# Four-layer pre-norm graph attention network over a dense adjacency matrix

A Trainium2 kernel in Tile, and a series of changes to it. Each change is traced through the code, then its result is given.

The kernel runs four attention layers on each batch: layers 0, 1 and 3 are single-head graph attention (`Gat`, or `FarGat` in the arm for large scores), and layer 2 is four-head dot-product attention (`Heads`). Two streams of batches are interleaved in `units`, so the pieces of the next unit's `begin` are issued between the `front` and `back` steps of the current one, and output work is put off through `later`. The transposed adjacency `edge_t` and the values `hv` stay in the `held` pool, while activations, scores and node features rotate through the tagged slots of `big`, with all eight PSUM banks in one tile `ps`. Layer 2 splits its features into a high and a low F32R part and sums four products per score. Tile orders the engines from the accesses to each tile, and a tile's slot passes on only after every access to its previous holder.

## The inputs

The reference program's inputs, by name, type and shape:

~~~text
x: float32 [8, 2048, 128]
adj: int32 [2048, 2048]
L0_gnn_W: float32 [128, 128]
L0_gnn_a: float32 [1, 256]
L1_gnn_W: float32 [128, 128]
L1_gnn_a: float32 [256]
L3_gnn_W: float32 [128, 128]
L3_gnn_a: float32 [256, 1]
L3_gnn_node_weights: float32 [2048]
L3_gnn_node_bias: float32 [2048]
L3_gnn_ln_gamma: float32 [128]
L3_gnn_ln_beta: float32 [128]
~~~

## The kernel

This version passes the check below.

~~~python
from contextlib import ExitStack
import concourse.bass as bass
import concourse.tile as tile
from concourse import mybir
from concourse._compat import with_exitstack
from concourse.masks import make_identity
F32 = mybir.dt.float32
F32R = mybir.dt.float32r
BF16 = mybir.dt.bfloat16
I32 = mybir.dt.int32
U8 = mybir.dt.uint8
AF = mybir.ActivationFunctionType
OP = mybir.AluOpType
PSUM = bass.MemoryType.PSUM
P = 128
HEADS = 4
HD = 32
HE = HD + 1
SLOPE = 0.2
EPS = 1e-5
L2_SHIFT = -64.0
FAR = 2.0**53
LIMIT = 60.0
@with_exitstack
def adj_preln_d4(ctx: ExitStack, tc: tile.TileContext, x, adj, w0, a0, w1, a1, w3, a3,
                 node_w, node_b, gamma, beta, out):
    nc = tc.nc
    B, N, C = x.shape
    NB = N // P
    HB = NB // 2
    NG = NB // 4
    CE = C + 1
    assert B % 2 == 0 and C == P and N == 2048 and HEADS * HD == C
    const = ctx.enter_context(tc.tile_pool(name="const", bufs=1))
    prep = ExitStack()
    pw = prep.enter_context(tc.tile_pool(name="pw", bufs=1, space=PSUM)).tile([P, 512], F32, name="pw")
    ident = const.tile([P, P], F32, name="ident")
    make_identity(nc, ident)
    ident_h = const.tile([P, P], BF16, name="ident_h")
    nc.vector.tensor_copy(ident_h, ident)
    shift = const.tile([P, 1], F32, name="shift")
    nc.vector.memset(shift, L2_SHIFT)
    neg_half = const.tile([P, NB], F32, name="neg_half")
    nc.vector.memset(neg_half, -0.5)
    ones = const.tile([P, P], F32, name="ones")
    nc.vector.memset(ones, 1.0)
    def load(src, shape, name):
        t = const.tile(shape, F32, name=name)
        nc.scalar.dma_start(out=t, in_=src)
        return t
    w0_sb = load(w0, [P, C], "w0_sb")
    w1_sb = load(w1, [P, C], "w1_sb")
    w3_sb = load(w3, [P, C], "w3_sb")
    a0_sb = load(a0.rearrange("o (t p) -> p (o t)", p=P), [P, 2], "a0_sb")
    a1_sb = load(a1.rearrange("(t p) -> p t", p=P), [P, 2], "a1_sb")
    a3_sb = load(a3.rearrange("(t p) o -> p (t o)", p=P), [P, 2], "a3_sb")
    nw_sb = load(node_w.rearrange("(n p) -> p n", p=P), [P, NB], "nw_sb")
    nb_sb = load(node_b.rearrange("(n p) -> p n", p=P), [P, NB], "nb_sb")
    gamma_col = load(gamma.rearrange("(p o) -> p o", o=1), [P, 1], "gamma_col")
    beta_col = load(beta.rearrange("(p o) -> p o", o=1), [P, 1], "beta_col")
    gamma_sb = load(gamma.partition_broadcast(P), [P, C], "gamma_sb")
    beta_sb = load(beta.partition_broadcast(P), [P, C], "beta_sb")
    def transposed(src, name):
        nc.tensor.transpose(pw[:, :P], src, ident)
        t = const.tile([P, P], F32, name=name)
        nc.vector.tensor_copy(t, pw[:, :P])
        return t
    def projected(w_io, w_oi, a_sb, name):
        rhs = const.tile([P, C + 2], F32, name=f"rhs{name}")
        nc.vector.tensor_copy(rhs[:, :C], w_io)
        nc.tensor.matmul(pw[:, :2], lhsT=w_oi, rhs=a_sb, start=True, stop=True)
        nc.vector.tensor_copy(rhs[:, C:], pw[:, :2])
        return rhs
    rhs0 = projected(transposed(w0_sb, "w0_t"), w0_sb, a0_sb, "0")
    rhs1 = projected(w1_sb, transposed(w1_sb, "w1_t"), a1_sb, "1")
    ga = const.tile([P, 4], F32, name="ga")
    nc.vector.tensor_mul(ga[:, 0:2], a3_sb, gamma_col.to_broadcast([P, 2]))
    nc.vector.tensor_mul(ga[:, 2:4], a3_sb, beta_col.to_broadcast([P, 2]))
    rhs3 = projected(w3_sb, transposed(w3_sb, "w3_t"), ga[:, 0:2], "3")
    nc.tensor.matmul(pw[:, :4], lhsT=ones, rhs=ga, start=True, stop=True)
    tot3 = const.tile([P, 4], F32, name="tot3")
    nc.vector.tensor_copy(tot3, pw[:, :4])
    nw1_sb = const.tile([P, NB], F32, name="nw1_sb")
    nc.vector.tensor_scalar(nw1_sb, nw_sb, 1.0, None, op0=OP.add)
    beta2_sb = const.tile([P, C], F32, name="beta2_sb")
    nc.vector.tensor_scalar(beta2_sb, beta_sb, 2.0, None, op0=OP.mult)
    sq = const.tile([P, 6], F32, name="sq")
    for k, t in enumerate((rhs0[:, C:], rhs1[:, C:], ga[:, 0:2])):
        nc.vector.tensor_mul(sq[:, k * 2:k * 2 + 2], t, t)
    nc.tensor.matmul(pw[:, :6], lhsT=ones, rhs=sq, start=True, stop=True)
    far = const.tile([P, 8], F32, name="far")
    nc.vector.tensor_scalar(far[:, :6], pw[:, :6], (LIMIT * 0.5) ** 2 / C, None, op0=OP.is_le)
    nc.vector.tensor_mul(far[:, 6:8], tot3[:, 2:4], tot3[:, 2:4])
    nc.vector.tensor_scalar(far[:, 6:8], far[:, 6:8], (LIMIT * 0.5) ** 2, None, op0=OP.is_le)
    near = const.tile([P, 2], F32, name="near")
    nc.vector.tensor_reduce(near[:, 0:1], far, axis=mybir.AxisListType.X, op=OP.min)
    near_i = const.tile([P, 1], I32, name="near_i")
    nc.vector.tensor_copy(near_i, near[:, 0:1])
    prep.close()
    def run(ctx, general):
        stat = ctx.enter_context(tc.tile_pool(name="stat", bufs=2))
        big = ctx.enter_context(tc.tile_pool(name="big", bufs=2))
        held = ctx.enter_context(tc.tile_pool(name="held", bufs=1))
        psum = ctx.enter_context(tc.tile_pool(name="psum", bufs=1, space=PSUM))
        ps = psum.tile([P, 8, 512], F32, name="ps")
        SCORES = (6, 4, 2)
        SUMS = ((5, 6, 7), (2, 1, 0))
        turn = [0]
        def score_banks():
            turn[0] = (turn[0] + 1) % 3
            return SCORES[turn[0]]
        def z_tile():
            return big.tile([P, N], F32, tag="z", name="z", bufs=3)
        def half_tile(name):
            return big.tile([P, HB, C], F32, tag=name, name=name)
        X = {}
        def load_x(b):
            X[b] = big.tile([P, NB, C], F32, tag="x", name="x")
            nc.sync.dma_start(out=X[b], in_=x[b].rearrange("(n p) c -> p n c", p=P))
        load_x(0)
        edge_t = held.tile([P, NB, N], U8, name="edge_t")
        for i in range(NB):
            raw = big.tile([P, N], I32, tag="z", name="raw", bufs=3)
            nc.sync.dma_start(out=raw, in_=adj[i * P:(i + 1) * P, :])
            edge = big.tile([P, N], BF16, tag="hw", name="edge")
            nc.vector.tensor_scalar(edge, raw, 0.0, None, op0=OP.is_gt)
            lo = (i % 3) * 2
            pv = ps[:, lo:lo + 2, :].rearrange("p b t -> p (b t)").bitcast(BF16)
            pv = pv.rearrange("p (k t) -> p k t", t=P)
            for k in range(NB):
                nc.tensor.transpose(pv[:, k, :], edge[:, k * P:(k + 1) * P], ident_h)
            nc.scalar.copy(edge_t[:, :, i * P:(i + 1) * P], pv)
        hv = held.tile([P, NB, HEADS, HE], F32, name="hv")
        nc.gpsimd.memset(hv[:, :, :, HD:HE], 1.0)
        def moments_part(st, mv, block, n0, n1):
            for n in range(n0, n1):
                nc.vector.bn_stats(out=st[:, n, :], in_=block(n))
                nc.vector.bn_aggr(out=mv[:, n, :], in_=st[:, n, :])
        def moments_end(mv, name):
            var = stat.tile([P, NB], F32, tag="var", name=f"var{name}")
            nc.vector.tensor_scalar(var, mv[:, :, 1], EPS, None, op0=OP.add)
            rstd = stat.tile([P, NB], F32, tag=f"rstd{name}", name=f"rstd{name}")
            nc.gpsimd.tensor_tensor(out=rstd, in0=var, in1=neg_half, op=OP.pow)
            nmr = stat.tile([P, NB], F32, tag=f"nmr{name}", name=f"nmr{name}")
            nc.vector.scalar_tensor_tensor(nmr, mv[:, :, 0], -1.0, rstd, op0=OP.mult, op1=OP.mult)
            return rstd, nmr
        class Unit:
            def __init__(self, b, layer):
                self.b, self.layer = b, layer
            def begin(self, banks):
                b, layer = self.b, self.layer
                out = []
                def first():
                    if b not in X:
                        load_x(b)
                    self.xb = X[b]
                    self.st = stat.tile([P, NB, 6], F32, tag="st", name="stx")
                    self.mv = stat.tile([P, NB, 2], F32, tag="mv", name="mvx")
                def stats(q):
                    moments_part(self.st, self.mv, lambda n: self.xb[:, n, :], q * 4, q * 4 + 4)
                def end():
                    self.rstd, self.nmr = moments_end(self.mv, "x")
                    self.hw = [None, None]
                    if layer == 2:
                        self.h_t = big.tile([P, N], F32R, tag="h_hi", name="h_hi", bufs=1)
                        self.l_t = big.tile([P, N], F32R, tag="h_lo", name="h_lo", bufs=1)
                    else:
                        self.h_t = big.tile([P, N], F32, tag="h_t", name="h_t", bufs=1)
                        self.y = big.tile([P, NB, CE], F32, tag="y", name="y")
                        self.cr = stat.tile([P, 2, NB], F32, tag="cr", name="cr")
                def rows(q):
                    half = q // 2
                    if q % 2 == 0:
                        self.hw[half] = half_tile("hw")
                    for k in range(4):
                        n = q * 4 + k
                        h = self.hw[half][:, q % 2 * 4 + k, :]
                        nc.scalar.activation(h, self.xb[:, n, :], AF.Relu,
                                             scale=self.rstd[:, n:n + 1], bias=self.nmr[:, n:n + 1])
                def scaled(q):
                    for k in range(4):
                        n = q * 4 + k
                        h = self.hw[q // 2][:, q % 2 * 4 + k, :]
                        nc.vector.tensor_scalar(h, h, nw1_sb[:, n:n + 1], nb_sb[:, n:n + 1],
                                                op0=OP.mult, op1=OP.add)
                def kept(half):
                    nc.vector.tensor_copy(
                        hv[:, half * HB:(half + 1) * HB, :, :HD],
                        self.hw[half].rearrange("p n (h d) -> p n h d", d=HD))
                def turned(half):
                    lo = banks()
                    pv = ps[:, lo:lo + 2, :]
                    pk = pv.rearrange("p b (k t) -> p (b k) t", t=P)
                    for k in range(HB):
                        nc.tensor.transpose(pk[:, k, :], self.hw[half][:, k, :], ident)
                    flat = pv.rearrange("p b t -> p (b t)")
                    sl = slice(half * N // 2, (half + 1) * N // 2)
                    nc.scalar.copy(self.h_t[:, sl], flat)
                    if layer == 2:
                        nc.vector.tensor_sub(self.l_t[:, sl], flat, self.h_t[:, sl].bitcast(F32))
                def project(q):
                    lo = banks()
                    pv = ps[:, lo:lo + 2, :].rearrange("p b (k c) -> p (b k) c", c=256)
                    rhs = {0: rhs0, 1: rhs1, 3: rhs3}[layer]
                    for k in range(4):
                        n = q * 4 + k
                        nc.tensor.matmul(pv[:, k, :C + 2], lhsT=self.h_t[:, n * P:(n + 1) * P],
                                         rhs=rhs, start=True, stop=True)
                    sl = slice(q * 4, q * 4 + 4)
                    if layer == 3:
                        if q == 0:
                            self.wh = big.tile([P, NB, C], F32, tag="wh", name="wh", bufs=1)
                            self.sraw = stat.tile([P, 2, NB], F32, tag="sraw", name="sraw")
                        nc.scalar.copy(self.wh[:, sl, :], pv[:, :, :C])
                        nc.vector.tensor_copy(self.sraw[:, :, sl],
                                              pv[:, :, C:C + 2].rearrange("p k c -> p c k"))
                        return
                    self.exps(pv[:, :, C], pv[:, :, C + 1], sl)
                    nc.vector.tensor_mul(self.y[:, sl, :C], pv[:, :, :C],
                                         self.y[:, sl, C:CE].to_broadcast([P, 4, C]))
                def norm_first():
                    self.st = stat.tile([P, NB, 6], F32, tag="st", name="sth")
                    self.mv = stat.tile([P, NB, 2], F32, tag="mv", name="mvh")
                def norm_stats(q):
                    moments_part(self.st, self.mv, lambda n: self.wh[:, n, :], q * 4, q * 4 + 4)
                def norm_end():
                    self.rstd3, self.nmr3 = rstd, nmr = moments_end(self.mv, "h")
                    s = stat.tile([P, 2, NB], F32, tag="s3", name="s3")
                    for k in range(2):
                        nc.vector.tensor_scalar(s[:, k, :], nmr, tot3[:, k:k + 1],
                                                tot3[:, 2 + k:3 + k], op0=OP.mult, op1=OP.add)
                        nc.vector.tensor_mul(self.sraw[:, k, :], self.sraw[:, k, :], rstd)
                    nc.vector.tensor_add(s, s, self.sraw)
                    self.exps(s[:, 0, :], s[:, 1, :], slice(0, NB))
                def normed(q):
                    for n in range(q * 4, q * 4 + 4):
                        nc.scalar.activation(self.wh[:, n, :], self.wh[:, n, :], AF.Identity,
                                             scale=self.rstd3[:, n:n + 1], bias=self.nmr3[:, n:n + 1])
                def weighted(q):
                    sl = slice(q * 4, q * 4 + 4)
                    nc.vector.tensor_mul(self.y[:, sl, :C], self.wh[:, sl, :],
                                         self.y[:, sl, C:CE].to_broadcast([P, 4, C]))
                def spread(half):
                    if half == 0:
                        self.r = big.tile([P, N], F32, tag="r", name="r")
                    which = 0 if general else 1
                    lo = banks()
                    pv = ps[:, lo:lo + 2, :]
                    pk = pv.rearrange("p b (k t) -> p (b k) t", t=P)
                    for k in range(HB):
                        n = half * HB + k
                        nc.tensor.transpose(pk[:, k, :], self.cr[:, which, n:n + 1].to_broadcast([P, P]), ident)
                    nc.scalar.copy(self.r[:, half * N // 2:(half + 1) * N // 2],
                                   pv.rearrange("p b t -> p (b t)"))
                def add(f, *a):
                    out.append(lambda: f(*a))
                add(first)
                for q in range(4):
                    add(stats, q)
                add(end)
                add(lambda: None)
                for q in range(3):
                    add(rows, q)
                    if layer == 3:
                        add(scaled, q)
                if layer == 2:
                    add(kept, 0)
                add(turned, 0)
                add(rows, 3)
                if layer == 3:
                    add(scaled, 3)
                add(lambda: None)
                if layer == 2:
                    add(kept, 1)
                add(turned, 1)
                if layer == 2:
                    return out
                for q in range(4):
                    add(project, q)
                if layer == 3:
                    add(norm_first)
                    for q in range(4):
                        add(norm_stats, q)
                    add(norm_end)
                    add(lambda: None)
                    for q in range(4):
                        add(normed, q)
                        if q:
                            add(weighted, q - 1)
                    add(weighted, 3)
                add(spread, 0)
                add(spread, 1)
                return out
            def exps(self, s1, s2, sl):
                if general:
                    nc.gpsimd.memset(self.y[:, sl, C], 1.0)
                    nc.scalar.mul(self.cr[:, 0, sl], s2, 1.0 / FAR)
                    nc.scalar.copy(self.cr[:, 1, sl], s1)
                    return
                nc.scalar.activation(self.y[:, sl, C], s2, AF.Exp, scale=SLOPE)
                nc.scalar.activation(self.cr[:, 0, sl], s2, AF.Exp, scale=1.0 - SLOPE)
                nc.scalar.activation(self.cr[:, 1, sl], s1, AF.Exp, scale=SLOPE - 1.0)
            def out_first(self, half, later):
                layer = self.layer
                xs = X[self.b][:, half * HB:(half + 1) * HB, :]
                r = stat.tile([P, HB], F32, tag="rs", name="rs")
                a = half_tile("oa") if layer != 1 else None
                e = half_tile("oe") if layer == 0 else None
                for g in range(3):
                    i0, i1 = g * 3, min(g * 3 + 3, HB)
                    acc = ps[:, SUMS[half][g], :(i1 - i0) * CE].rearrange("p (k c) -> p k c", c=CE)
                    nc.vector.reciprocal(r[:, i0:i1], acc[:, :, C])
                    for i in range(i0, i1):
                        o = acc[:, i - i0, :C]
                        if layer == 1:
                            nc.vector.scalar_tensor_tensor(xs[:, i, :], o, r[:, i:i + 1], xs[:, i, :],
                                                           op0=OP.mult, op1=OP.add)
                        elif layer == 0:
                            nc.scalar.activation(e[:, i, :], o, AF.Exp, scale=r[:, i:i + 1])
                            nc.scalar.activation(a[:, i, :], o, AF.Relu, scale=r[:, i:i + 1])
                        else:
                            nc.scalar.activation(a[:, i, :], o, AF.Copy, scale=r[:, i:i + 1])
                if layer == 0:
                    later(8.0, lambda: self.out_elu(xs, a, e))
                elif layer == 3:
                    later(6.0, lambda: self.out_norm(half, xs, a, later))
            def out_norm(self, half, xs, a, later):
                nc.vector.tensor_add(a, a, self.wh[:, half * HB:(half + 1) * HB, :])
                nc.vector.tensor_mul(a, a, gamma_sb[:, None, :].to_broadcast([P, HB, C]))
                nc.vector.tensor_add(a, a, beta2_sb[:, None, :].to_broadcast([P, HB, C]))
                e = half_tile("oe")
                nc.scalar.activation(e, a, AF.Exp)
                nc.scalar.activation(a, a, AF.Relu)
                def last():
                    self.out_elu(xs, a, e)
                    lo = half * HB * P
                    nc.sync.dma_start(
                        out=out[self.b, lo:lo + HB * P, :].rearrange("(n p) c -> p n c", p=P),
                        in_=xs)
                    if half == 1:
                        del X[self.b]
                later(6.0, last)
            def out_elu(self, xs, a, e):
                nc.vector.scalar_tensor_tensor(xs, e, 1.0, xs, op0=OP.min, op1=OP.add)
                nc.vector.scalar_tensor_tensor(xs, a, -1.0, xs, op0=OP.add, op1=OP.add)
        class Gat(Unit):
            steps = NB
            us = 4.0
            def front(self, s):
                half, jj = divmod(s, HB)
                z = z_tile().rearrange("p (j t) -> p j t", j=2)
                sl = slice(half * N // 2, (half + 1) * N // 2)
                for j in range(2):
                    jb = jj * 2 + j
                    nc.vector.scalar_tensor_tensor(z[:, j, :], self.r[:, sl],
                                                   self.cr[:, 0, jb:jb + 1], edge_t[:, jb, sl],
                                                   op0=OP.max, op1=OP.mult)
                self.z = getattr(self, "z", {})
                self.z[s] = z
            def back(self, s, later):
                half, jj = divmod(s, HB)
                z = self.z.pop(s)
                for j in range(2):
                    jb = jj * 2 + j
                    for i in range(HB):
                        k = i % 3
                        nc.tensor.matmul(ps[:, SUMS[half][i // 3], k * CE:(k + 1) * CE],
                                         lhsT=z[:, j, i * P:(i + 1) * P], rhs=self.y[:, jb, :],
                                         start=(jb == 0 and k == 0), stop=(jb == NB - 1),
                                         skip_group_check=True)
                if jj == HB - 1:
                    self.out_first(half, later)
        class FarGat(Unit):
            steps = NB
            us = 20.0
            def front(self, i):
                pass
            def back(self, i, later):
                raw = big.tile([P, N], I32, tag="z", name="raw", bufs=3)
                nc.sync.dma_start(out=raw, in_=adj[i * P:(i + 1) * P, :])
                none = z_tile()
                nc.vector.tensor_scalar(none, raw, 0.0, -1.0, op0=OP.is_le, op1=OP.mult)
                z = z_tile()
                top = stat.tile([P, 1], F32, tag="top", name="top")
                nc.vector.tensor_tensor_reduce(out=z, in0=self.r, in1=none, scale=FAR,
                                               scalar=-3.0e38, op0=OP.add, op1=OP.max, accum_out=top)
                s1 = self.cr[:, 1, i:i + 1]
                t = stat.tile([P, 4], F32, tag="t", name="t")
                nc.vector.tensor_add(t[:, 0:1], top, s1)
                nc.vector.scalar_tensor_tensor(t[:, 1:2], t[:, 0:1], SLOPE, t[:, 0:1],
                                               op0=OP.mult, op1=OP.max)
                nc.vector.tensor_sub(t[:, 2:3], s1, t[:, 1:2])
                nc.vector.scalar_tensor_tensor(t[:, 3:4], s1, SLOPE, t[:, 1:2],
                                               op0=OP.mult, op1=OP.subtract)
                nc.scalar.activation(none, z, AF.Exp, scale=SLOPE, bias=t[:, 3:4])
                nc.scalar.activation(z, z, AF.Exp, bias=t[:, 2:3])
                nc.vector.tensor_max(z, z, none)
                zt = none.rearrange("p (k t) -> p k t", t=P)
                for half in range(2):
                    pv = ps[:, 3:5, :]
                    pk = pv.rearrange("p b (k t) -> p (b k) t", t=P)
                    for k in range(HB):
                        lo = (half * HB + k) * P
                        nc.tensor.transpose(pk[:, k, :], z[:, lo:lo + P], ident)
                    nc.scalar.copy(none[:, half * N // 2:(half + 1) * N // 2],
                                   pv.rearrange("p b t -> p (b t)"))
                half, i = divmod(i, HB)
                k = i % 3
                for jb in range(NB):
                    nc.tensor.matmul(ps[:, SUMS[half][i // 3], k * CE:(k + 1) * CE],
                                     lhsT=zt[:, jb, :], rhs=self.y[:, jb, :],
                                     start=(jb == 0 and k == 0), stop=(jb == NB - 1),
                                     skip_group_check=True)
                if i == HB - 1:
                    self.out_first(half, later)
        class Heads(Unit):
            steps = NG * NB
            us = 2.7
            def front(self, s):
                g, jb = divmod(s, NB)
                z = z_tile().rearrange("p (h t) -> p h t", h=HEADS)
                ts, js = slice(g * 512, (g + 1) * 512), slice(jb * P, (jb + 1) * P)
                lo = [score_banks(), score_banks()]
                for lhs, rhs in ((0, 0), (0, 1), (1, 0), (1, 1)):
                    for h in range(HEADS):
                        rows = slice(h * HD, (h + 1) * HD)
                        nc.tensor.matmul(ps[:, lo[h // 2] + h % 2, :],
                                         lhsT=(self.h_t, self.l_t)[lhs][rows, js],
                                         rhs=(self.h_t, self.l_t)[rhs][rows, ts],
                                         start=lhs + rhs == 0, stop=lhs + rhs == 2,
                                         tile_position=(h * HD, 0))
                for pair in range(2):
                    nc.scalar.activation(z[:, pair * 2:pair * 2 + 2, :],
                                         ps[:, lo[pair]:lo[pair] + 2, :], AF.Exp, bias=shift)
                nc.vector.tensor_mul(z, z, edge_t[:, jb, None, ts].to_broadcast([P, HEADS, 512]))
                self.z = getattr(self, "z", {})
                self.z[s] = z
            def back(self, s, later):
                g, jb = divmod(s, NB)
                z = self.z.pop(s)
                for pair in range(2):
                    for h in range(2):
                        nc.tensor.matmul(ps[h * 64:h * 64 + HE, pair, :],
                                         lhsT=hv[:, jb, pair * 2 + h, :], rhs=z[:, pair * 2 + h, :],
                                         start=(jb == 0), stop=(jb == NB - 1))
                    if jb == NB - 1:
                        o_t = big.tile([P, 512], F32, tag="o_t", name="o_t")
                        nc.scalar.copy(o_t, ps[:, pair, :])
                        later(2.6, lambda o_t=o_t, pair=pair: self.out(g, pair, o_t))
            def out(self, g, pair, o_t):
                lo = score_banks()
                pv = ps[:, lo, :].rearrange("p (k e) -> p k e", k=4)
                for k in range(4):
                    nc.tensor.transpose(pv[:, k, :], o_t[:, k * P:(k + 1) * P], ident)
                pv = pv.rearrange("p k (h e) -> p k h e", h=2)
                r = stat.tile([P, 4, 2, 1], F32, tag="r2", name="r2")
                nc.vector.reciprocal(r, pv[:, :, :, HD:HE])
                o = big.tile([P, 4, 2, HD], F32, tag="o", name="o")
                nc.vector.tensor_mul(o, pv[:, :, :, :HD], r.to_broadcast([P, 4, 2, HD]))
                xs = X[self.b][:, g * 4:g * 4 + 4, pair * 64:(pair + 1) * 64]
                nc.vector.tensor_add(xs, xs, o.rearrange("p k h d -> p k (h d)"))
        streams = [[(Heads if layer == 2 else FarGat if general else Gat)(b, layer)
                    for b in range(k, B, 2) for layer in range(4)] for k in range(2)]
        units = [streams[0][0]]
        for n in range(len(streams[0])):
            units += streams[0][n + 1:n + 2] + streams[1][n:n + 1]
        waiting = []
        def later(us, f):
            waiting.append([us, f])
        def pass_time(us):
            for w in list(waiting):
                w[0] -= us
                if w[0] <= 0:
                    waiting.remove(w)
                    w[1]()
        def flush():
            while waiting:
                waiting.pop(0)[1]()
        AHEAD = 2
        for piece in units[0].begin(lambda: 3):
            piece()
        for n, u in enumerate(units):
            nxt = units[n + 1] if n + 1 < len(units) else None
            overlaps = nxt is not None and nxt.b != u.b
            pieces = []
            if overlaps:
                pieces = nxt.begin(score_banks if u.layer == 2 else (lambda: 3))
            total, done = len(pieces), 0
            room = u.steps - 4
            if n == 0:
                for s in range(AHEAD):
                    u.front(s)
            for s in range(u.steps):
                if s + AHEAD < u.steps:
                    u.front(s + AHEAD)
                elif overlaps and not (u.layer != 2 and nxt.layer == 2):
                    nxt.front(s + AHEAD - u.steps)
                elif overlaps and s == u.steps - 1:
                    turn[0] = 2
                    nxt.front(0)
                u.back(s, later)
                while done < total and done < total * (s + 1) / room:
                    pieces[done]()
                    done += 1
                pass_time(u.us)
            if overlaps and u.layer != 2 and nxt.layer == 2:
                nxt.front(1)
            if nxt is not None and not overlaps:
                flush()
                for piece in nxt.begin(score_banks if u.layer == 2 else (lambda: 3)):
                    piece()
                for s in range(AHEAD):
                    nxt.front(s)
        flush()
    ok = nc.values_load(near_i[0:1, 0:1], min_val=0, max_val=1)
    with tc.If(ok > 0) as arm:
        with ExitStack() as inner:
            run(inner, False)
    with arm.Else():
        with ExitStack() as inner:
            run(inner, True)
_INS = ["x", "adj", "L0_gnn_W", "L0_gnn_a", "L1_gnn_W", "L1_gnn_a", "L3_gnn_W", "L3_gnn_a",
        "L3_gnn_node_weights", "L3_gnn_node_bias", "L3_gnn_ln_gamma", "L3_gnn_ln_beta"]
def kernel(**inputs):
    import numpy as _np
    import concourse.bacc as _bacc
    from concourse.bass_utils import run_bass_kernel_spmd as _run
    nc = _bacc.Bacc("TRN2", target_bir_lowering=False, num_devices=1)
    arrays, args = {}, []
    for name in _INS:
        a = _np.ascontiguousarray(inputs[name])
        arrays[f"in_{name}_dram"] = a
        args.append(nc.dram_tensor(f"in_{name}_dram", a.shape, mybir.dt.from_np(a.dtype),
                                   kind="ExternalInput").ap())
    args.append(nc.dram_tensor("out_0_dram", inputs["x"].shape, F32, kind="ExternalOutput").ap())
    with tile.TileContext(nc) as tc:
        adj_preln_d4(tc, *args)
    r = _run(nc, [arrays], core_ids=[0])
    return r.results[0]["out_0_dram"]
~~~

## The check

Each version is built for the chip and then run in the instruction-level simulator with its race detector on. The run must end, and the outputs must be finite and agree with the reference within bounds. A version can fail by a data race (a PSUM bank conflict among them), a semaphore race, a deadlock, NaN or inf, wrong values, a read of memory that it has not written, or a refusal by the build. The simulator fills memory that was never written with NaN and refuses most reads of bytes that still belong to an earlier tile. Tile gives a tile its slot at its first write; tiles of one tag take their slots in the order in which the code first writes them, while other ready work may be reordered; a deadlock over slots is found when the kernel is built.

## Change 1, to the kernel above

~~~diff
--- before.py
+++ after.py
@@ -130,6 +130,8 @@
             for k in range(NB):
                 nc.tensor.transpose(pv[:, k, :], edge[:, k * P:(k + 1) * P], ident_h)
             nc.scalar.copy(edge_t[:, :, i * P:(i + 1) * P], pv)
+        hi_lo = held.tile([P, 2, N], F32R, name="hi_lo")
+        lo_hi = held.tile([P, 2, N], F32R, name="lo_hi")
         hv = held.tile([P, NB, HEADS, HE], F32, name="hv")
         nc.gpsimd.memset(hv[:, :, :, HD:HE], 1.0)
         def moments_part(st, mv, block, n0, n1):
@@ -162,8 +164,8 @@
                     self.rstd, self.nmr = moments_end(self.mv, "x")
                     self.hw = [None, None]
                     if layer == 2:
-                        self.h_t = big.tile([P, N], F32R, tag="h_hi", name="h_hi", bufs=1)
-                        self.l_t = big.tile([P, N], F32R, tag="h_lo", name="h_lo", bufs=1)
+                        self.h_t = big.tile([P, N], F32R, tag="h_t", name="h_hi", bufs=1)
+                        self.l_t = big.tile([P, N], F32R, tag="y", name="h_lo")
                     else:
                         self.h_t = big.tile([P, N], F32, tag="h_t", name="h_t", bufs=1)
                         self.y = big.tile([P, NB, CE], F32, tag="y", name="y")
@@ -198,6 +200,16 @@
                     nc.scalar.copy(self.h_t[:, sl], flat)
                     if layer == 2:
                         nc.vector.tensor_sub(self.l_t[:, sl], flat, self.h_t[:, sl].bitcast(F32))
+                def stacked():
+                    hi, lo = self.h_t.bitcast(F32), self.l_t.bitcast(F32)
+                    for head in range(HEADS):
+                        pair, at = head // 2, head % 2 * 64
+                        rows_ = slice(head * HD, (head + 1) * HD)
+                        for t, first_, second in ((hi_lo, hi, lo), (lo_hi, lo, hi)):
+                            tf = t.bitcast(F32)
+                            nc.sync.dma_start(out=tf[at:at + HD, pair, :], in_=first_[rows_, :])
+                            nc.sync.dma_start(out=tf[at + HD:at + 64, pair, :],
+                                              in_=second[rows_, :])
                 def project(q):
                     lo = banks()
                     pv = ps[:, lo:lo + 2, :].rearrange("p b (k c) -> p (b k) c", c=256)
@@ -515,6 +527,8 @@
     ok = nc.values_load(near_i[0:1, 0:1], min_val=0, max_val=1)
     with tc.If(ok > 0) as arm:
         with ExitStack() as inner:
+            inner.enter_context(tc.manual_schedule(engines={
+                mybir.EngineType.PE, mybir.EngineType.Activation, mybir.EngineType.DVE}))
             run(inner, False)
     with arm.Else():
         with ExitStack() as inner:
~~~

The change declares `hi_lo` and `lo_hi`, moves layer 2's `h_hi` and `h_lo` onto the tags `h_t` and `y`, defines `stacked` without queuing it, and puts PE, Activation and DVE under `manual_schedule` in the first arm. Two things are to be checked: whether the next unit's `h_t` can get its slot while `Heads.front` still reads `self.h_t`, and whether all pools fit in SBUF.

Layer 2 writes `self.h_t` under tag `h_t`, which has `bufs=1`. `stacked` is never queued, and `Heads.front` reads that tile in all 64 steps. After batch 0's layer 2 comes batch 1's layer 1, with 20 pieces spread over `room = 60`. Piece 10, `turned(0)`, is issued at `s = 30`, after `front(32)`. Its `nc.scalar.copy(self.h_t[:, sl], flat)` needs the one slot, which `h_hi` keeps until `front(63)` has read it.

Activation runs in program order, so the `Exp` calls of `front(33)` onwards stand behind that copy. PE's next write to the bank pair that `turned(0)` filled waits for the copy to read it, and fronts 34 to 63 lie behind that write. The copy waits for `front(63)`, and `front(63)` waits for the copy.

Space is no obstacle: about 8 KiB `const`, 2.5 `stat`, 118 `big` and 72.25 `held` make 201 of the 208 KiB usable (the Trainium skill, "SBUF — State Buffer"). From `B = 4` on, the two `x` slots close another circle, but only in batch 1's layer 2, which is issued later.

Verdict: it deadlocks.

Result: the version deadlocked.

~~~text
DeadlockException: Deadlock detected!
Tile x_4799 (needed by I-4800, InstDMACopy from kernel.py::119) is waiting for a slot of tag 'x' (without tag= or offset=, a tile's tag is its name) of pool 'big' (bufs=2); all of that tag's slots are held by x_1154, x_174.
Tile h_t_2491 (needed by I-2894, InstTensorCopy from kernel.py::200) is waiting for a slot of tag 'h_t' (without tag= or offset=, a tile's tag is its name) of pool 'big' (bufs=1); all of that tag's slots are held by h_hi_1711.
If the tiles on a line above must be live at the same time, raise bufs= for their tag or give some of them another tag.
  line 550, in kernel: with tile.TileContext(nc) as tc:
~~~

## Change 2, to the kernel above

~~~diff
--- before.py
+++ after.py
@@ -82,8 +82,7 @@
     nc.vector.tensor_copy(tot3, pw[:, :4])
     nw1_sb = const.tile([P, NB], F32, name="nw1_sb")
     nc.vector.tensor_scalar(nw1_sb, nw_sb, 1.0, None, op0=OP.add)
-    beta2_sb = const.tile([P, C], F32, name="beta2_sb")
-    nc.vector.tensor_scalar(beta2_sb, beta_sb, 2.0, None, op0=OP.mult)
+    nc.vector.tensor_scalar(beta_sb, beta_sb, 2.0, None, op0=OP.mult)
     sq = const.tile([P, 6], F32, name="sq")
     for k, t in enumerate((rhs0[:, C:], rhs1[:, C:], ga[:, 0:2])):
         nc.vector.tensor_mul(sq[:, k * 2:k * 2 + 2], t, t)
@@ -115,7 +114,7 @@
             return big.tile([P, HB, C], F32, tag=name, name=name)
         X = {}
         def load_x(b):
-            X[b] = big.tile([P, NB, C], F32, tag="x", name="x")
+            X[b] = big.tile([P, NB, C], F32, tag="x", name="x", bufs=3)
             nc.sync.dma_start(out=X[b], in_=x[b].rearrange("(n p) c -> p n c", p=P))
         load_x(0)
         edge_t = held.tile([P, NB, N], U8, name="edge_t")
@@ -130,6 +129,8 @@
             for k in range(NB):
                 nc.tensor.transpose(pv[:, k, :], edge[:, k * P:(k + 1) * P], ident_h)
             nc.scalar.copy(edge_t[:, :, i * P:(i + 1) * P], pv)
+        hi_lo = held.tile([P, 2, N], F32R, name="hi_lo")
+        lo_hi = held.tile([P, 2, N], F32R, name="lo_hi")
         hv = held.tile([P, NB, HEADS, HE], F32, name="hv")
         nc.gpsimd.memset(hv[:, :, :, HD:HE], 1.0)
         def moments_part(st, mv, block, n0, n1):
@@ -198,6 +199,16 @@
                     nc.scalar.copy(self.h_t[:, sl], flat)
                     if layer == 2:
                         nc.vector.tensor_sub(self.l_t[:, sl], flat, self.h_t[:, sl].bitcast(F32))
+                def stacked():
+                    hi, lo = self.h_t.bitcast(F32), self.l_t.bitcast(F32)
+                    for head in range(HEADS):
+                        pair, at = head // 2, head % 2 * 64
+                        rows_ = slice(head * HD, (head + 1) * HD)
+                        for t, first_, second in ((hi_lo, hi, lo), (lo_hi, lo, hi)):
+                            tf = t.bitcast(F32)
+                            nc.sync.dma_start(out=tf[at:at + HD, pair, :], in_=first_[rows_, :])
+                            nc.sync.dma_start(out=tf[at + HD:at + 64, pair, :],
+                                              in_=second[rows_, :])
                 def project(q):
                     lo = banks()
                     pv = ps[:, lo:lo + 2, :].rearrange("p b (k c) -> p (b k) c", c=256)
@@ -274,6 +285,7 @@
                     add(kept, 1)
                 add(turned, 1)
                 if layer == 2:
+                    add(stacked)
                     return out
                 for q in range(4):
                     add(project, q)
@@ -327,7 +339,7 @@
             def out_norm(self, half, xs, a, later):
                 nc.vector.tensor_add(a, a, self.wh[:, half * HB:(half + 1) * HB, :])
                 nc.vector.tensor_mul(a, a, gamma_sb[:, None, :].to_broadcast([P, HB, C]))
-                nc.vector.tensor_add(a, a, beta2_sb[:, None, :].to_broadcast([P, HB, C]))
+                nc.vector.tensor_add(a, a, beta_sb[:, None, :].to_broadcast([P, HB, C]))
                 e = half_tile("oe")
                 nc.scalar.activation(e, a, AF.Exp)
                 nc.scalar.activation(a, a, AF.Relu)
@@ -420,18 +432,16 @@
                 g, jb = divmod(s, NB)
                 z = z_tile().rearrange("p (h t) -> p h t", h=HEADS)
                 ts, js = slice(g * 512, (g + 1) * 512), slice(jb * P, (jb + 1) * P)
-                lo = [score_banks(), score_banks()]
-                for lhs, rhs in ((0, 0), (0, 1), (1, 0), (1, 1)):
-                    for h in range(HEADS):
-                        rows = slice(h * HD, (h + 1) * HD)
-                        nc.tensor.matmul(ps[:, lo[h // 2] + h % 2, :],
-                                         lhsT=(self.h_t, self.l_t)[lhs][rows, js],
-                                         rhs=(self.h_t, self.l_t)[rhs][rows, ts],
-                                         start=lhs + rhs == 0, stop=lhs + rhs == 2,
-                                         tile_position=(h * HD, 0))
                 for pair in range(2):
-                    nc.scalar.activation(z[:, pair * 2:pair * 2 + 2, :],
-                                         ps[:, lo[pair]:lo[pair] + 2, :], AF.Exp, bias=shift)
+                    lo = score_banks()
+                    for rhs in (hi_lo, lo_hi):
+                        for h in range(2):
+                            rows = slice(h * 64, (h + 1) * 64)
+                            nc.tensor.matmul(ps[:, lo + h, :], lhsT=hi_lo[rows, pair, js],
+                                             rhs=rhs[rows, pair, ts],
+                                             start=rhs is hi_lo, stop=rhs is lo_hi)
+                    nc.scalar.activation(z[:, pair * 2:pair * 2 + 2, :], ps[:, lo:lo + 2, :], AF.Exp,
+                                         bias=shift)
                 nc.vector.tensor_mul(z, z, edge_t[:, jb, None, ts].to_broadcast([P, HEADS, 512]))
                 self.z = getattr(self, "z", {})
                 self.z[s] = z
@@ -455,7 +465,7 @@
                 pv = pv.rearrange("p k (h e) -> p k h e", h=2)
                 r = stat.tile([P, 4, 2, 1], F32, tag="r2", name="r2")
                 nc.vector.reciprocal(r, pv[:, :, :, HD:HE])
-                o = big.tile([P, 4, 2, HD], F32, tag="o", name="o")
+                o = big.tile([P, 4, 2, HD], F32, tag="o", name="o", bufs=1)
                 nc.vector.tensor_mul(o, pv[:, :, :, :HD], r.to_broadcast([P, 4, 2, HD]))
                 xs = X[self.b][:, g * 4:g * 4 + 4, pair * 64:(pair + 1) * 64]
                 nc.vector.tensor_add(xs, xs, o.rearrange("p k h d -> p k (h d)"))
@@ -515,6 +525,8 @@
     ok = nc.values_load(near_i[0:1, 0:1], min_val=0, max_val=1)
     with tc.If(ok > 0) as arm:
         with ExitStack() as inner:
+            inner.enter_context(tc.manual_schedule(engines={
+                mybir.EngineType.PE, mybir.EngineType.Activation, mybir.EngineType.DVE}))
             run(inner, False)
     with arm.Else():
         with ExitStack() as inner:
~~~

The change feeds `Heads.front` from DMA-stacked `hi_lo` and `lo_hi`, gives `x` three buffers and `o` one, doubles `beta_sb` in place, and schedules three engines manually in the first arm. Two things are to be checked: whether `const`, `held`, `big` and `stat` fit in SBUF with `h_hi` and `h_lo` on their own tags, and whether the two stacked matmuls sum the same four products.

`held` has `edge_t` at 32 KiB per partition, `hv` at 8.25, and now `hi_lo` and `lo_hi` at 2 × 2048 × 4 bytes, 16 KiB each: 72.25 KiB. `big` keeps `h_t`, `h_hi` and `h_lo` as three tags of 8 KiB. Its other tags are `x` 24, `z` 24, `hw` 8, `y` 16.1, `wh` 8, `r` 16, `oa` and `oe` 8 each, `o_t` 4 and `o` 1, so `big` takes about 141 KiB. `const`, without `beta2_sb`, takes about 7.5 and `stat` 2.5.

Of 208 KiB usable, `const`, `stat` and `big` leave under 57 KiB, and `held` asks for 72.25. The 1.5 KiB saved on `o` and `beta2_sb` do not offset 8 for `x` and 32 for the stacked tiles.

The scores themselves hold. Each 64-row slice of `hi_lo` has a head's high rows above its low rows, and `lo_hi` has them swapped. The first matmul gives high·high plus low·low, and the second adds the two cross products. The layout of `held` is where the build stops.

Verdict: the build refuses it.

Result: the version was refused by the build.

~~~text
ValueError: Not enough space for pool "held" with 72.25 kb per partition, max_allocated=0 in MemoryType.SB. There was 56.75 kb per partition left
  Pool allocated at kernel.py:102
  line 549, in kernel: adj_preln_d4(tc, *args)
~~~

## Change 3, to the kernel above

~~~diff
--- before.py
+++ after.py
@@ -115,7 +115,7 @@
             return big.tile([P, HB, C], F32, tag=name, name=name)
         X = {}
         def load_x(b):
-            X[b] = big.tile([P, NB, C], F32, tag="x", name="x")
+            X[b] = big.tile([P, NB, C], F32, tag="x", name="x", bufs=3)
             nc.sync.dma_start(out=X[b], in_=x[b].rearrange("(n p) c -> p n c", p=P))
         load_x(0)
         edge_t = held.tile([P, NB, N], U8, name="edge_t")
@@ -130,6 +130,8 @@
             for k in range(NB):
                 nc.tensor.transpose(pv[:, k, :], edge[:, k * P:(k + 1) * P], ident_h)
             nc.scalar.copy(edge_t[:, :, i * P:(i + 1) * P], pv)
+        hi_lo = held.tile([P, 2, N], F32R, name="hi_lo")
+        lo_hi = held.tile([P, 2, N], F32R, name="lo_hi")
         hv = held.tile([P, NB, HEADS, HE], F32, name="hv")
         nc.gpsimd.memset(hv[:, :, :, HD:HE], 1.0)
         def moments_part(st, mv, block, n0, n1):
@@ -162,8 +164,8 @@
                     self.rstd, self.nmr = moments_end(self.mv, "x")
                     self.hw = [None, None]
                     if layer == 2:
-                        self.h_t = big.tile([P, N], F32R, tag="h_hi", name="h_hi", bufs=1)
-                        self.l_t = big.tile([P, N], F32R, tag="h_lo", name="h_lo", bufs=1)
+                        self.h_t = big.tile([P, N], F32R, tag="h_t", name="h_hi", bufs=1)
+                        self.l_t = big.tile([P, N], F32R, tag="y", name="h_lo")
                     else:
                         self.h_t = big.tile([P, N], F32, tag="h_t", name="h_t", bufs=1)
                         self.y = big.tile([P, NB, CE], F32, tag="y", name="y")
@@ -198,6 +200,16 @@
                     nc.scalar.copy(self.h_t[:, sl], flat)
                     if layer == 2:
                         nc.vector.tensor_sub(self.l_t[:, sl], flat, self.h_t[:, sl].bitcast(F32))
+                def stacked():
+                    hi, lo = self.h_t.bitcast(F32), self.l_t.bitcast(F32)
+                    for head in range(HEADS):
+                        pair, at = head // 2, head % 2 * 64
+                        rows_ = slice(head * HD, (head + 1) * HD)
+                        for t, first_, second in ((hi_lo, hi, lo), (lo_hi, lo, hi)):
+                            tf = t.bitcast(F32)
+                            nc.sync.dma_start(out=tf[at:at + HD, pair, :], in_=first_[rows_, :])
+                            nc.sync.dma_start(out=tf[at + HD:at + 64, pair, :],
+                                              in_=second[rows_, :])
                 def project(q):
                     lo = banks()
                     pv = ps[:, lo:lo + 2, :].rearrange("p b (k c) -> p (b k) c", c=256)
@@ -274,6 +286,7 @@
                     add(kept, 1)
                 add(turned, 1)
                 if layer == 2:
+                    add(stacked)
                     return out
                 for q in range(4):
                     add(project, q)
@@ -420,18 +433,16 @@
                 g, jb = divmod(s, NB)
                 z = z_tile().rearrange("p (h t) -> p h t", h=HEADS)
                 ts, js = slice(g * 512, (g + 1) * 512), slice(jb * P, (jb + 1) * P)
-                lo = [score_banks(), score_banks()]
-                for lhs, rhs in ((0, 0), (0, 1), (1, 0), (1, 1)):
-                    for h in range(HEADS):
-                        rows = slice(h * HD, (h + 1) * HD)
-                        nc.tensor.matmul(ps[:, lo[h // 2] + h % 2, :],
-                                         lhsT=(self.h_t, self.l_t)[lhs][rows, js],
-                                         rhs=(self.h_t, self.l_t)[rhs][rows, ts],
-                                         start=lhs + rhs == 0, stop=lhs + rhs == 2,
-                                         tile_position=(h * HD, 0))
                 for pair in range(2):
-                    nc.scalar.activation(z[:, pair * 2:pair * 2 + 2, :],
-                                         ps[:, lo[pair]:lo[pair] + 2, :], AF.Exp, bias=shift)
+                    lo = score_banks()
+                    for rhs in (hi_lo, lo_hi):
+                        for h in range(2):
+                            rows = slice(h * 64, (h + 1) * 64)
+                            nc.tensor.matmul(ps[:, lo + h, :], lhsT=hi_lo[rows, pair, js],
+                                             rhs=rhs[rows, pair, ts],
+                                             start=rhs is hi_lo, stop=rhs is lo_hi)
+                    nc.scalar.activation(z[:, pair * 2:pair * 2 + 2, :], ps[:, lo:lo + 2, :], AF.Exp,
+                                         bias=shift)
                 nc.vector.tensor_mul(z, z, edge_t[:, jb, None, ts].to_broadcast([P, HEADS, 512]))
                 self.z = getattr(self, "z", {})
                 self.z[s] = z
@@ -515,6 +526,8 @@
     ok = nc.values_load(near_i[0:1, 0:1], min_val=0, max_val=1)
     with tc.If(ok > 0) as arm:
         with ExitStack() as inner:
+            inner.enter_context(tc.manual_schedule(engines={
+                mybir.EngineType.PE, mybir.EngineType.Activation, mybir.EngineType.DVE}))
             run(inner, False)
     with arm.Else():
         with ExitStack() as inner:
~~~

The change scores `Heads` from DMA-stacked `hi_lo` and `lo_hi`, moves `h_hi` and `h_lo` onto the tags `h_t` and `y`, gives `x` three buffers, and schedules three engines manually in the first arm. Two things are to be checked: whether `const`, `held`, `big` and `stat` together fit in SBUF, and whether program order on those engines lets every slot wait be satisfied by earlier work.

`held` now consists of `edge_t` 32 KiB, `hv` 8.25, and `hi_lo` and `lo_hi` 16 each, 72.25 KiB per partition. In `big`, `h_hi` joins the single slot of `h_t`, and `h_lo`, 8192 bytes, fits a `y` slot of 8256, which saves 16 KiB. The third `x` buffer adds 16 × 128 × 4 bytes, 8 KiB. `o` still has two slots, 2 KiB in all, and `big` comes to about 126.1 KiB. `const`, with `beta2_sb` still in it, takes about 8 and `stat` 2.5.

Those three pools leave a little over 71 KiB of the 208 usable, and `held` needs 72.25. The shortfall is about one KiB, but a pool cannot be placed in part.

Program order holds no circle. With three `x` slots the third batch loads without waiting for the first. `stacked` is the last reader of `h_hi` and `h_lo` and is queued before the next unit writes `h_t`. The layout of `held` fails regardless of any ordering.

Verdict: the build refuses it.

Result: the version was refused by the build.

~~~text
ValueError: Not enough space for pool "held" with 72.25 kb per partition, max_allocated=0 in MemoryType.SB. There was 71.25 kb per partition left
  Pool allocated at kernel.py:103
  line 550, in kernel: adj_preln_d4(tc, *args)
~~~

## Change 4, to the kernel above

~~~diff
--- before.py
+++ after.py
@@ -130,6 +130,8 @@
             for k in range(NB):
                 nc.tensor.transpose(pv[:, k, :], edge[:, k * P:(k + 1) * P], ident_h)
             nc.scalar.copy(edge_t[:, :, i * P:(i + 1) * P], pv)
+        hi_lo = held.tile([P, 2, N], F32R, name="hi_lo")
+        lo_hi = held.tile([P, 2, N], F32R, name="lo_hi")
         hv = held.tile([P, NB, HEADS, HE], F32, name="hv")
         nc.gpsimd.memset(hv[:, :, :, HD:HE], 1.0)
         def moments_part(st, mv, block, n0, n1):
@@ -162,8 +164,8 @@
                     self.rstd, self.nmr = moments_end(self.mv, "x")
                     self.hw = [None, None]
                     if layer == 2:
-                        self.h_t = big.tile([P, N], F32R, tag="h_hi", name="h_hi", bufs=1)
-                        self.l_t = big.tile([P, N], F32R, tag="h_lo", name="h_lo", bufs=1)
+                        self.h_t = big.tile([P, N], F32R, tag="h_t", name="h_hi", bufs=1)
+                        self.l_t = big.tile([P, N], F32R, tag="y", name="h_lo")
                     else:
                         self.h_t = big.tile([P, N], F32, tag="h_t", name="h_t", bufs=1)
                         self.y = big.tile([P, NB, CE], F32, tag="y", name="y")
@@ -198,6 +200,16 @@
                     nc.scalar.copy(self.h_t[:, sl], flat)
                     if layer == 2:
                         nc.vector.tensor_sub(self.l_t[:, sl], flat, self.h_t[:, sl].bitcast(F32))
+                def stacked():
+                    hi, lo = self.h_t.bitcast(F32), self.l_t.bitcast(F32)
+                    for head in range(HEADS):
+                        pair, at = head // 2, head % 2 * 64
+                        rows_ = slice(head * HD, (head + 1) * HD)
+                        for t, first_, second in ((hi_lo, hi, lo), (lo_hi, lo, hi)):
+                            tf = t.bitcast(F32)
+                            nc.sync.dma_start(out=tf[at:at + HD, pair, :], in_=first_[rows_, :])
+                            nc.sync.dma_start(out=tf[at + HD:at + 64, pair, :],
+                                              in_=second[rows_, :])
                 def project(q):
                     lo = banks()
                     pv = ps[:, lo:lo + 2, :].rearrange("p b (k c) -> p (b k) c", c=256)
@@ -274,6 +286,7 @@
                     add(kept, 1)
                 add(turned, 1)
                 if layer == 2:
+                    add(stacked)
                     return out
                 for q in range(4):
                     add(project, q)
@@ -420,18 +433,16 @@
                 g, jb = divmod(s, NB)
                 z = z_tile().rearrange("p (h t) -> p h t", h=HEADS)
                 ts, js = slice(g * 512, (g + 1) * 512), slice(jb * P, (jb + 1) * P)
-                lo = [score_banks(), score_banks()]
-                for lhs, rhs in ((0, 0), (0, 1), (1, 0), (1, 1)):
-                    for h in range(HEADS):
-                        rows = slice(h * HD, (h + 1) * HD)
-                        nc.tensor.matmul(ps[:, lo[h // 2] + h % 2, :],
-                                         lhsT=(self.h_t, self.l_t)[lhs][rows, js],
-                                         rhs=(self.h_t, self.l_t)[rhs][rows, ts],
-                                         start=lhs + rhs == 0, stop=lhs + rhs == 2,
-                                         tile_position=(h * HD, 0))
                 for pair in range(2):
-                    nc.scalar.activation(z[:, pair * 2:pair * 2 + 2, :],
-                                         ps[:, lo[pair]:lo[pair] + 2, :], AF.Exp, bias=shift)
+                    lo = score_banks()
+                    for rhs in (hi_lo, lo_hi):
+                        for h in range(2):
+                            rows = slice(h * 64, (h + 1) * 64)
+                            nc.tensor.matmul(ps[:, lo + h, :], lhsT=hi_lo[rows, pair, js],
+                                             rhs=rhs[rows, pair, ts],
+                                             start=rhs is hi_lo, stop=rhs is lo_hi)
+                    nc.scalar.activation(z[:, pair * 2:pair * 2 + 2, :], ps[:, lo:lo + 2, :], AF.Exp,
+                                         bias=shift)
                 nc.vector.tensor_mul(z, z, edge_t[:, jb, None, ts].to_broadcast([P, HEADS, 512]))
                 self.z = getattr(self, "z", {})
                 self.z[s] = z
~~~

The change stacks layer 2's high and low parts by DMA into `hi_lo` and `lo_hi`, computes each score with two 64-row matmuls, and moves `h_hi` and `h_lo` onto the tags `h_t` and `y`. Two things are to be checked: whether the shared slots are released before the next unit's `h_t` and `y` need them, and whether the stacked rows yield the same four products.

After `turned(1)`, `stacked` issues 16 DMAs, which are the last readers of `h_hi` and `h_lo`; the score matmuls of `Heads.front` read only `hi_lo` and `lo_hi`. All pieces are issued by `s = 11` of the preceding 16-step unit. The next `h_t` is written later, in `turned(0)` during the `Heads` unit or after it, so the slot depends only on earlier work. For `y`, two slots serve the current and the next unit: batch 0's `h_lo` takes the slot of layer 1's `y`, last read by that unit's final `back`, and is itself released before batch 0's layer 3 writes its `y`. The next layer 2's `stacked` overwrites `hi_lo` and `lo_hi`, and Tile makes it wait for the earlier unit's reads of them. Space is about 201 of 208 KiB.

For each head, `hi_lo` holds 32 high rows above 32 low rows, and `lo_hi` the reverse; `pair` and `at` place all four heads on 128 partitions. The first matmul gives high·high plus low·low, the second high·low plus low·high. `start` is set once per bank, and `lo + h` keeps the two heads in separate banks, which matters because a starting matmul clears the written bits of its whole bank on the quadrants that it writes (the Trainium skill, "PSUM — Partial Sum Buffer"). The four products are intact.

Verdict: it passes the check.

Result: the version passed the check.

## Change 5, on top of change 4

~~~diff
--- before.py
+++ after.py
@@ -526,6 +526,7 @@
     ok = nc.values_load(near_i[0:1, 0:1], min_val=0, max_val=1)
     with tc.If(ok > 0) as arm:
         with ExitStack() as inner:
+            inner.enter_context(tc.manual_schedule())
             run(inner, False)
     with arm.Else():
         with ExitStack() as inner:
~~~

The change enters `tc.manual_schedule()` with no engine list around `run(inner, False)`, leaving the general arm as it was. Two things are to be checked: whether `load_x` can obtain an `x` slot without waiting on `out_elu` or an output DMA issued later on the same engines, and whether every other tag's slot wait is satisfied by work earlier in program order.

`load_x` writes tag `x`, which has the pool's two buffers. From `B = 4` on, `units` runs batch 0's layer 3, then batch 1's layer 2, during which batch 2's layer 0 begins. The final `out_first` of batch 0 queues `out_norm` with 6.0 left, and one `pass_time(4.0)` leaves 2.0. At `s = 0` of the next unit, piece 0 issues `load_x(2)` first; then `out_norm` runs and queues `last` with another 6.0. Three passes of 2.7 bring `last` to `s = 3`.

With no engine exempt from program order, `nc.sync` has `load_x(2)` ahead of the output DMA in `last`. The load needs a slot, but `X[0]` and `X[1]` hold both. `X[0]` is released only after that output DMA, which stands behind the load on the same engine. On DVE, `stats(0)` at `s = 3` also waits for the load and stands ahead of `out_elu`.

The other tags are sound: `stacked` frees `h_t` and `y`, and `z` has three slots for two steps ahead. The `x` circle alone stops the schedule.

Verdict: it deadlocks.

Result: the version deadlocked.

~~~text
DeadlockException: Deadlock detected!
Tile x_4295 (needed by I-4296, InstDMACopy from kernel.py::119) is waiting for a slot of tag 'x' (without tag= or offset=, a tile's tag is its name) of pool 'big' (bufs=2); all of that tag's slots are held by x_1154, x_174.
If the tiles on a line above must be live at the same time, raise bufs= for their tag or give some of them another tag.
  line 548, in kernel: with tile.TileContext(nc) as tc:
~~~

## Change 6, on top of change 4

~~~diff
--- before.py
+++ after.py
@@ -82,8 +82,7 @@
     nc.vector.tensor_copy(tot3, pw[:, :4])
     nw1_sb = const.tile([P, NB], F32, name="nw1_sb")
     nc.vector.tensor_scalar(nw1_sb, nw_sb, 1.0, None, op0=OP.add)
-    beta2_sb = const.tile([P, C], F32, name="beta2_sb")
-    nc.vector.tensor_scalar(beta2_sb, beta_sb, 2.0, None, op0=OP.mult)
+    nc.vector.tensor_scalar(beta_sb, beta_sb, 2.0, None, op0=OP.mult)
     sq = const.tile([P, 6], F32, name="sq")
     for k, t in enumerate((rhs0[:, C:], rhs1[:, C:], ga[:, 0:2])):
         nc.vector.tensor_mul(sq[:, k * 2:k * 2 + 2], t, t)
@@ -115,7 +114,7 @@
             return big.tile([P, HB, C], F32, tag=name, name=name)
         X = {}
         def load_x(b):
-            X[b] = big.tile([P, NB, C], F32, tag="x", name="x")
+            X[b] = big.tile([P, NB, C], F32, tag="x", name="x", bufs=3)
             nc.sync.dma_start(out=X[b], in_=x[b].rearrange("(n p) c -> p n c", p=P))
         load_x(0)
         edge_t = held.tile([P, NB, N], U8, name="edge_t")
@@ -340,7 +339,7 @@
             def out_norm(self, half, xs, a, later):
                 nc.vector.tensor_add(a, a, self.wh[:, half * HB:(half + 1) * HB, :])
                 nc.vector.tensor_mul(a, a, gamma_sb[:, None, :].to_broadcast([P, HB, C]))
-                nc.vector.tensor_add(a, a, beta2_sb[:, None, :].to_broadcast([P, HB, C]))
+                nc.vector.tensor_add(a, a, beta_sb[:, None, :].to_broadcast([P, HB, C]))
                 e = half_tile("oe")
                 nc.scalar.activation(e, a, AF.Exp)
                 nc.scalar.activation(a, a, AF.Relu)
@@ -466,7 +465,7 @@
                 pv = pv.rearrange("p k (h e) -> p k h e", h=2)
                 r = stat.tile([P, 4, 2, 1], F32, tag="r2", name="r2")
                 nc.vector.reciprocal(r, pv[:, :, :, HD:HE])
-                o = big.tile([P, 4, 2, HD], F32, tag="o", name="o")
+                o = big.tile([P, 4, 2, HD], F32, tag="o", name="o", bufs=1)
                 nc.vector.tensor_mul(o, pv[:, :, :, :HD], r.to_broadcast([P, 4, 2, HD]))
                 xs = X[self.b][:, g * 4:g * 4 + 4, pair * 64:(pair + 1) * 64]
                 nc.vector.tensor_add(xs, xs, o.rearrange("p k h d -> p k (h d)"))
@@ -526,6 +525,8 @@
     ok = nc.values_load(near_i[0:1, 0:1], min_val=0, max_val=1)
     with tc.If(ok > 0) as arm:
         with ExitStack() as inner:
+            inner.enter_context(tc.manual_schedule(engines={
+                mybir.EngineType.PE, mybir.EngineType.Activation, mybir.EngineType.DVE}))
             run(inner, False)
     with arm.Else():
         with ExitStack() as inner:
~~~

The change gives `x` three buffers and `o` one, doubles `beta_sb` in place instead of making `beta2_sb`, and schedules PE, Activation and DVE manually in the first arm. Two things are to be checked: whether the pools fit in SBUF with the third `x` buffer, and whether each slot wait on those three engines is met by work that precedes it in program order.

`held` needs 72.25 KiB: 32 for `edge_t`, 8.25 for `hv`, 16 for each stacked tile. `big` starts at about 118 KiB, gains 8 for the third `x` and gives back 1 for `o`, hence about 125.1. `const` loses the 512 bytes of `beta2_sb` and takes about 7.5; `stat` takes 2.5. That is just under the 208 KiB usable. Doubling in place is safe, since `beta_sb` has no other reader before `out_norm`.

For program order, `load_x(2)` at `s = 0` of batch 1's layer 2 takes the unused third slot. `stats(0)` at `s = 3` therefore does not depend on batch 0's `last`, issued after it in that step. `X[3]` loads during batch 2's layer 1, three units after `X[0]`'s store.

The remaining waits also point backwards. `stacked` is issued before the next `h_t`. A new `y` replaces one whose last `back` is issued. `front(s + 2)` needs the `z` that `back(s - 1)` read. Each `tensor_mul` into `o` follows the previous `tensor_add` on DVE. `hw`, `r` and `wh` take over tiles of earlier units, and `oa`, `oe` and `o_t` take over tiles whose deferred readers are already issued.

Verdict: it passes the check.

Result: the version passed the check.

## Change 7, on top of change 4

~~~diff
--- before.py
+++ after.py
@@ -526,6 +526,8 @@
     ok = nc.values_load(near_i[0:1, 0:1], min_val=0, max_val=1)
     with tc.If(ok > 0) as arm:
         with ExitStack() as inner:
+            inner.enter_context(tc.manual_schedule(engines={
+                mybir.EngineType.PE, mybir.EngineType.Activation, mybir.EngineType.DVE}))
             run(inner, False)
     with arm.Else():
         with ExitStack() as inner:
~~~

The change enters `manual_schedule` for PE, Activation and DVE around `run(inner, False)`, with `x` still at two buffers. Two things are to be checked: whether the `stats` pieces of a newly loaded `X[b]` come after the deferred `last` that finishes the tile whose slot it takes, and whether the shared `h_t` and `y` slots are freed by work earlier in program order.

From `B = 4` on, batch 2's layer 0 begins during batch 1's layer 2, straight after batch 0's layer 3. Its 20 pieces are spread over `room = 60`: `load_x(2)` is issued at `s = 0` and `stats(0)` at `s = 3`. Batch 0's second half reaches `out_norm` in the `pass_time` of `s = 0`, which queues `last` with 6.0. Passes of 2.7 bring `last` to the end of `s = 3`, after the pieces of that step.

DVE is in program order, so the `bn_stats` of `X[2]` precede the `out_elu` of batch 0. They wait for the load of `X[2]`. The load waits for one of two `x` slots, held by `X[0]` and `X[1]`. `X[0]` is released after its output DMA, which needs `out_elu`, and `out_elu` stands behind `bn_stats`. Leaving `nc.sync` free to reorder does not open this circle.

The `h_t` and `y` slots do point backwards: `h_hi` and `h_lo` are last read by `stacked`, queued before the next unit writes either tag. The wait on `x` has no such earlier release, and nothing can proceed.

Verdict: it deadlocks.

Result: the version deadlocked.

~~~text
DeadlockException: Deadlock detected!
Tile x_4295 (needed by I-4296, InstDMACopy from kernel.py::119) is waiting for a slot of tag 'x' (without tag= or offset=, a tile's tag is its name) of pool 'big' (bufs=2); all of that tag's slots are held by x_1154, x_174.
If the tiles on a line above must be live at the same time, raise bufs= for their tag or give some of them another tag.
  line 549, in kernel: with tile.TileContext(nc) as tc:
~~~

## Change 8, on top of change 6

~~~diff
--- before.py
+++ after.py
@@ -525,8 +525,7 @@
     ok = nc.values_load(near_i[0:1, 0:1], min_val=0, max_val=1)
     with tc.If(ok > 0) as arm:
         with ExitStack() as inner:
-            inner.enter_context(tc.manual_schedule(engines={
-                mybir.EngineType.PE, mybir.EngineType.Activation, mybir.EngineType.DVE}))
+            inner.enter_context(tc.manual_schedule())
             run(inner, False)
     with arm.Else():
         with ExitStack() as inner:
~~~

The change drops the engine list from `tc.manual_schedule`, so the call around `run(inner, False)` no longer names only PE, Activation and DVE. Two things are to be checked: whether the `nc.sync` DMAs of `load_x`, `stacked` and `last` can each proceed without waiting on work behind them in program order, and whether the `nc.gpsimd` operations in `moments_end` can do the same.

In the first arm `nc.sync` starts with `load_x(0)` and 16 `raw` loads over three `z` slots; from the fourth on, each reuses a slot whose `tensor_scalar` was issued three iterations before. `load_x(1)` and `load_x(2)` take free `x` slots. Batch 0's final store, issued at `s = 3` of batch 1's layer 2, follows `load_x(2)` but owes it no slot. `load_x(3)` comes in batch 2's layer 1 and takes the slot of `X[0]`, whose store is already ahead of it. The `stacked` DMAs wait for the copy and `tensor_sub` of `turned`, and for the previous layer 2's reads of `hi_lo` and `lo_hi`, all issued earlier. Each store in `last` follows its `out_elu`.

On `nc.gpsimd` the arm has one `memset` of `hv` and the `pow` of each `moments_end`. The `pow` reads `var`, written by DVE just before, and `neg_half`, written in setup. Its `rstd` tags have two slots each, and the older holder's readers, `nmr`, the `sraw` product and the activations, belong to an earlier `begin`. Every wait on either engine is met by work in front of it.

Verdict: it passes the check.

Result: the version passed the check.
